# A change to a kernel

A Trainium2 kernel in Tile. Each change is traced through the code before it is run; then its result is given, and at the end why.

## The inputs

From the reference program:

~~~python
kernel_name = 'mk_gnn_preln_d4_gnn_r16_eb39a3'
~~~

The reference program's inputs, by name, type and shape:

~~~text
x: float32 [3125, 64]
src: int32 [100000]
dst: int32 [100000]
edge_attr_32: float32 [100000, 32]
edge_attr_64: float32 [100000, 64]
edge_attr_9: float32 [100000, 9]
edge_type_65: int32 [100000]
L0_gnn_Wq0: float32 [64, 64]
L0_gnn_bq0: float32 [64]
L0_gnn_Wk0: float32 [64, 64]
L0_gnn_bk0: float32 [64]
L0_gnn_Wv0: float32 [64, 64]
L0_gnn_bv0: float32 [64]
L0_gnn_We0: float32 [32, 64]
L0_gnn_Ws0: float32 [64, 64]
L0_gnn_bs0: float32 [64]
L0_gnn_Wq1: float32 [64, 64]
L0_gnn_bq1: float32 [64]
L0_gnn_Wk1: float32 [64, 64]
L0_gnn_bk1: float32 [64]
L0_gnn_Wv1: float32 [64, 64]
L0_gnn_bv1: float32 [64]
L0_gnn_We1: float32 [32, 64]
L0_gnn_Ws1: float32 [64, 64]
L0_gnn_bs1: float32 [64]
L0_gnn_Wq2: float32 [64, 64]
L0_gnn_bq2: float32 [64]
L0_gnn_Wk2: float32 [64, 64]
L0_gnn_bk2: float32 [64]
L0_gnn_Wv2: float32 [64, 64]
L0_gnn_bv2: float32 [64]
L0_gnn_We2: float32 [32, 64]
L0_gnn_Ws2: float32 [64, 64]
L0_gnn_bs2: float32 [64]
L0_gnn_prelu_a: float32 []
L1_gnn_Wq: float32 [64, 128]
L1_gnn_Cqk: float32 [64, 9, 128]
L1_gnn_Cv: float32 [64, 9, 128]
L1_gnn_k_w1: float32 [64, 64]
L1_gnn_k_b1: float32 [64]
L1_gnn_k_w2: float32 [64, 128]
L1_gnn_k_b2: float32 [128]
L1_gnn_v_w1: float32 [64, 64]
L1_gnn_v_b1: float32 [64]
L1_gnn_v_w2: float32 [64, 128]
L1_gnn_v_b2: float32 [128]
L1_gnn_W_out: float32 [128, 64]
L1_gnn_W_self: float32 [64, 64]
L1_gnn_gamma: float32 [64]
L1_gnn_beta: float32 [64]
L2_gnn_w1_l: float32 [64, 64]
L2_gnn_b1: float32 [64]
L2_gnn_w1_r: float32 [64, 64]
L2_gnn_w2_l: float32 [64, 64]
L2_gnn_b2: float32 [64]
L2_gnn_w2_r: float32 [64, 64]
L3_gnn_W: float32 [2, 65, 64, 64]
L3_gnn_root: float32 [2, 64, 64]
L3_gnn_bias: float32 [2, 64]
L3_gnn_res_W: float32 [2, 64, 64]
L3_gnn_res_b: float32 [2, 64]
~~~

## The kernel

This version passes the check below. Parts that the changes do not touch are left out, as marked.

~~~python
import math
from contextlib import ExitStack
import concourse.bass as bass
import concourse.tile as tile
from concourse import mybir
from concourse._compat import with_exitstack
F32 = mybir.dt.float32
BF16 = mybir.dt.bfloat16
I32 = mybir.dt.int32
AF = mybir.ActivationFunctionType
ALU = mybir.AluOpType
AX = mybir.AxisListType
PSUM = bass.MemoryType.PSUM
DRAM = bass.MemoryType.DRAM
P = 128
N = 3125
NP = 125
NT = 25
D = 64
E = 100000
NS = 784
EP = P * NS
G = 16
NG = NS // G
GE = P * G
LASTP = (E - (NG - 1) * GE) // G
LO = 64
HI = 49
QROWS = LO * HI
QX = 128
# ... lines 31 to 36 stand in the diff
def gnn_stack(ctx: ExitStack, tc: tile.TileContext, a: dict, out: bass.AP):
    nc = tc.nc
    V, S, PE, GP = nc.vector, nc.scalar, nc.tensor, nc.gpsimd
    const = ctx.enter_context(tc.tile_pool(name="const", bufs=1))
    node = ctx.enter_context(tc.tile_pool(name="node", bufs=1))
    wts = ctx.enter_context(tc.tile_pool(name="wts", bufs=2))
    dram = ctx.enter_context(tc.tile_pool(name="dram", bufs=1, space=DRAM))
    dcum = ctx.enter_context(tc.tile_pool(name="dcum", bufs=2, space=DRAM))
    def dma(dst, src):
        return nc.sync.dma_start(dst, src)
    def gather(dst, table, idx):
        return GP.indirect_dma_start(
            out=dst, out_offset=None, in_=table,
            in_offset=bass.IndirectOffsetOnAxis(ap=idx, axis=0),
        )
    def bcast_rows(ap, parts):
        n = ap.shape[-1]
        return bass.AP(tensor=ap.tensor, offset=ap.offset, ap=[[0, parts], [1, n]])
    def slots(table, g):
        return table.rearrange("(p j) f -> p j f", p=P)[:, g * G:(g + 1) * G, :]
    diff = const.tile([P, P], I32, name="diff")
    GP.iota(diff, pattern=[[1, P]], base=0, channel_multiplier=-1)
    ident = const.tile([P, P], F32, name="ident")
    V.tensor_scalar(ident, diff, 0.0, None, op0=ALU.is_equal)
    before = const.tile([P, P], F32, name="before")
# ... lines 62 to 67 stand in the diff
    dsti = const.tile([P, NS], I32, name="dsti")
    msgi = const.tile([P, NS], I32, name="msgi")
    wrel = const.tile([P, NS], F32, name="wrel")
    typf = const.tile([P, NS], F32, name="typf")
    same = const.tile([P, NS], F32, name="same")
    reset = const.tile([P, NS], F32, name="reset")
    prevm = const.tile([P, P], F32, name="prevm")
    prevt = const.tile([P, P], F32, name="prevt")
    prevneg = const.tile([P, P], F32, name="prevneg")
    begi = const.tile([NP, NT], I32, name="begi")
    endi = const.tile([NP, NT], I32, name="endi")
    cari = const.tile([NP, NT], I32, name="cari")
    rcnt = const.tile([NP, NT], F32, name="rcnt")
    tab = dram.tile([EP, ROW], F32, name="tab")
# ... lines 82 to 87 stand in the diff
        zeros = kp.tile([P, G, QX], F32, name="zeros")
# ... lines 89 to 96 stand in the diff
        V.tensor_copy(iof, iot)
        keys = {}
        for name, pad in (("dst", N), ("src", 0), ("edge_type_65", 0)):
            t = kp.tile([P, NG, G], I32, name=f"k_{name}")
            V.memset(t[:, NG - 1, :], pad)
            flat = a[name]
            full = flat[0:(NG - 1) * GE].rearrange("(g p j) -> p g j", p=P, j=G)
            for g0 in range(0, NG - 1, 16):
                dma(t[:, g0:g0 + 16, :], full[:, g0:g0 + 16, :])
# ... lines 106 to 108 left out
        dsf = kp.tile([P, NG, G], F32, name="dsf")
        digi = kp.tile([P, NG, G], I32, name="digi")
        lo = kp.tile([P, NG, G], F32, name="lo")
        hi = kp.tile([P, NG, G], F32, name="hi")
        for g0, g1 in ((0, 16), (16, 32), (32, NG)):
            sl = slice(g0, g1)
# ... lines 115 to 126 left out
        ph = pp.tile([HI, LO], F32, name="ph", tag="ph")
# ... lines 128 to 142 left out
        V.tensor_scalar(hexc, hexc, hoff, None, op0=ALU.add)
# ... lines 144 to 146 left out
        base = hexc
        for g in range(NG):
            last = g == NG - 1
            np_, ne = (LASTP, LASTP * G) if last else (P, GE)
            rows = rp.tile([P, G, ROW], F32, name="rows", tag="rows")
# ... lines 152 to 157 left out
            for name, c0, w in (("edge_attr_32", C32, DE), ("edge_attr_64", C64, DF), ("edge_attr_9", C9, DS)):
                src = a[name]
# ... lines 160 to 167 left out
            for j in range(G):
                for s0, s1 in ((0, G // 2), (G // 2, G)):
                    s0 = max(s0, j)
# ... lines 171 to 176 left out
            pt = pp.tile([HI, G, P], BF16, name="pt", tag="pt")
# ... lines 178 to 182 left out
            pb = pp.tile([P, G, LO], F32, name="pb", tag="pb")
            for j in range(G):
                PE.matmul(pb[:, j, :], lhsT=oht[:, j, :], rhs=free[:, j - 1, :] if j else base, start=True, stop=True)
            sel = wp.tile([P, G, LO], F32, name="sel", tag="sel")
# ... lines 187 to 196 left out
            base = free[:, G - 1, :]
# ... lines 198 to 204 left out
    with tc.tile_pool(name="fkey", bufs=1) as kp, tc.tile_pool(name="fwork", bufs=2) as wp, tc.tile_pool(
        name="fps", bufs=1, space=PSUM
    ) as pp:
# ... lines 208 to 214 left out
        V.scalar_tensor_tensor(msgi, srcf, float(R), typf, op0=ALU.mult, op1=ALU.add)
# ... lines 216 to 219 left out
        ps = pp.tile([P, 2, P], F32, name="pfl", tag="pfl")
# ... lines 221 to 229 left out
        for t, src in ((off, offt), (num, cntt)):
            dma(t, src.rearrange("h l -> (h l)")[0:N].rearrange("(p t) -> p t", t=NT))
        V.tensor_scalar(rcnt, num, 1.0, None, op0=ALU.max)
# ... lines 233 to 235 left out
        GP.iota(qi, pattern=[[1, NT]], base=EP, channel_multiplier=NT)
        V.tensor_copy(quo, qi)
        V.tensor_scalar(has, num, 0.0, None, op0=ALU.is_gt)
# ... lines 239 to 245 left out
        V.tensor_scalar(endf, endf, float(EP), None, op0=ALU.add)
# ... lines 247 to 251 left out
        V.tensor_scalar(tmp, rem, 0.0, None, op0=ALU.is_lt)
        V.tensor_sub(quo, quo, tmp)
        V.tensor_scalar(tmp, rem, float(NS), None, op0=ALU.is_ge)
        V.tensor_add(quo, quo, tmp)
        V.tensor_scalar(tmp, quo, float(NS), None, op0=ALU.mult)
        V.tensor_tensor(tmp, off, tmp, op=ALU.is_lt)
        V.scalar_tensor_tensor(quo, quo, float(-P), tmp, op0=ALU.add, op1=ALU.mult)
        V.tensor_scalar(quo, quo, float(P), None, op0=ALU.add)
# ... lines 260 to 264 left out
    def nodes(ap):
        return ap.rearrange("(p t) d -> p t d", t=NT)
    def store_nodes(dst, src):
        for p0, p1 in ((0, 112), (112, NP)):
            dma(dst[p0:p1], src[p0:p1])
    def layernorm_relu():
        with tc.tile_pool(name="ln", bufs=1) as lp:
            st = lp.tile([NP, 3, NT], F32, name="lnst")
            cen = lp.tile([NP, NT, D], F32, name="lncen")
            sq = lp.tile([NP, NT, D], F32, name="lnsq")
            V.tensor_reduce(st[:, 0, :], x, axis=AX.X, op=ALU.add)
            V.tensor_scalar(st[:, 0, :], st[:, 0, :], 1.0 / D, None, op0=ALU.mult)
            V.tensor_sub(cen, x, st[:, 0, :].unsqueeze(2).to_broadcast([NP, NT, D]))
            S.activation(sq, cen, AF.Square)
            V.tensor_reduce(st[:, 1, :], sq, axis=AX.X, op=ALU.add)
            S.activation(st[:, 2, :], st[:, 1, :], AF.Sqrt, bias=eps, scale=1.0 / D)
            V.reciprocal(st[:, 2, :], st[:, 2, :])
            V.tensor_mul(cen, cen, st[:, 2, :].unsqueeze(2).to_broadcast([NP, NT, D]))
            V.tensor_scalar(h, cen, 0.0, None, op0=ALU.max)
    def transposed(pool, pp, src, w, name, rows=None):
        t = pool.tile([rows or w, NT, NP], F32, name=name)
        if rows:
            V.memset(t[w:rows], 1.0)
        for t0 in range(0, NT, 4):
            n = min(4, NT - t0)
            ps = pp.tile([P, 4, P], F32, name="ptr", tag="ptr")
            for i in range(n):
                PE.transpose(ps[:w, i, :NP], src[:, t0 + i, :], ident[:NP, :NP])
            S.copy(t[:w, t0:t0 + n, :], ps[:w, :n, :NP])
        return t
    def spread_queries(pool, qt, qq, group):
        zq = pool.tile([QROWS - N, QX], F32, name="zq")
        V.memset(zq, 0.0)
        dma(qt[N:QROWS, :], zq)
        store_nodes(nodes(qt[0:N, :]), qq)
        for t in range(NT):
            st = GP.indirect_dma_start(
                out=qx[:], out_offset=bass.IndirectOffsetOnAxis(ap=begi[:, t:t + 1], axis=0),
# ... lines 303 to 306 left out
    def load_queries(qg, qt, g):
        if g:
            dma(qg, slots(qx[0:EP, :], g)[:, :, :])
        else:
            gather(qg[:, 0, :], qt[:], dsti[:, 0:1])
            dma(qg[:, 1:, :], slots(qx[0:EP, :], g)[:, 1:, :])
    def fill_queries(qg, prev, g):
        for j in range(G):
            if prev is not None:
                V.scalar_tensor_tensor(qg[:, j, :], prev, same[:, g * G + j:g * G + j + 1], qg[:, j, :],
                                       op0=ALU.mult, op1=ALU.add)
# ... lines 318 to 329 left out
    def edge_softmax(H, VW, group, name):
# ... lines 331 to 335 left out
        with tc.tile_pool(name="sm", bufs=3) as sp:
# ... lines 337 to 341 left out
            for g in range(NG):
# ... lines 343 to 349 left out
                for i in range(H):
                    V.tensor_tensor_scan(mt[:, i, 1:], rs, alpha[:, :, i], mt[:, i, 0:1], op0=ALU.add, op1=ALU.max)
                dw = sp.tile([P, 2, H, G], F32, name="dw")
                V.tensor_add(dw[:, 0], mt[:, :, :G], rs.unsqueeze(1).to_broadcast([P, H, G]))
                V.tensor_sub(dw[:, 0], dw[:, 0], mt[:, :, 1:])
                V.tensor_sub(dw[:, 1], alpha.rearrange("p g h -> p h g"), mt[:, :, 1:])
                S.activation(dw, dw, AF.Exp)
# ... lines 357 to 359 left out
                S.copy(data[:, :, :, VW], w)
                S.copy(data[:, :, :, SW], mt[:, :, 1:].rearrange("p h g -> p g h"))
                for j in range(G):
                    if prev is not None:
                        if H <= 2:
                            for i in range(H):
                                V.scalar_tensor_tensor(data[:, j, i, :SW], prev[:, i, :SW], dw[:, 0, i, j:j + 1],
                                                       data[:, j, i, :SW], op0=ALU.mult, op1=ALU.add)
                        else:
                            t = sp.tile([P, H, SW], F32, name="dec")
                            V.tensor_mul(t, prev[:, :, :SW], dw[:, 0, :, j:j + 1].to_broadcast([P, H, SW]))
                            V.tensor_add(data[:, j, :, :SW], data[:, j, :, :SW], t)
                    prev = data[:, j]
                mprev = mt
                dma(slots(cum[0:EP, :], g), data.rearrange("p g h w -> p g (h w)"))
            V.tensor_copy(tail, prev)
# ... lines 376 to 382 stand in the diff
                PE.matmul(pm, lhsT=tail[:, i, SW:W].to_broadcast([P, P]), rhs=ident, start=True, stop=True)
                am = cp.tile([P, P], F32, name="am")
                V.tensor_add(am, pm, prevneg)
                V.tensor_reduce(cr[:, i, SW:W], am, axis=AX.X, op=ALU.max)
                V.tensor_scalar(am, am, cr[:, i, SW:W], None, op0=ALU.subtract)
                S.activation(am, am, AF.Exp)
                V.tensor_mul(am, am, prevt)
                pt = pp.tile([P, P], F32, name="pt")
                PE.transpose(pt, am, ident)
                at = cp.tile([P, P], F32, name="at")
                V.tensor_copy(at, pt)
                pv = pp.tile([P, SW], F32, name="pv")
                PE.matmul(pv, lhsT=at, rhs=tail[:, i, :SW], start=True, stop=True)
                V.tensor_copy(cr[:, i, :SW], pv)
            dma(car[0:P, :], cr.rearrange("p h w -> p (h w)"))
    def merged(pool, cum, car, H, VW):
# ... lines 399 to 407 left out
        S.activation(mm, mm, AF.Exp)
        for i, t in enumerate((e, c)):
            for k in range(H):
                V.tensor_mul(t[:, :, k, :SW], t[:, :, k, :SW],
                             mm[:, i, :, k:k + 1].to_broadcast([NP, NT, SW]))
        V.tensor_add(e[:, :, :, :SW], e[:, :, :, :SW], c[:, :, :, :SW])
        V.tensor_scalar(mx, e[:, :, :, VW], 1e-16, None, op0=ALU.add)
        V.reciprocal(mx, mx)
        o = pool.tile([NP, NT, H, VW], F32, name="osm")
# ... lines 417 to 423 stand in the diff
            zr = sp.tile([1, D], F32, name="zr", bufs=1)
            V.memset(zr, 0.0)
# ... lines 426 to 431 stand in the diff
                if weight is not None:
                    V.tensor_mul(m, m, weight[:, g * G:(g + 1) * G].unsqueeze(2).to_broadcast([P, G, D]))
                for j in range(G):
                    if prev is not None:
                        V.scalar_tensor_tensor(m[:, j, :], prev, same[:, g * G + j:g * G + j + 1], m[:, j, :],
                                               op0=ALU.mult, op1=ALU.add)
                    prev = m[:, j, :]
                dma(slots(cum[0:EP, :], g), m)
            pv = pp.tile([P, D], F32, name="pv")
            PE.matmul(pv, lhsT=prevm, rhs=prev, start=True, stop=True)
            cr = sp.tile([P, D], F32, name="cr", bufs=1)
            V.tensor_copy(cr, pv)
            dma(car[0:P, :], cr)
        e, c = end_rows(pool, cum, car, D)
        V.tensor_add(e, e, c)
        return e
    dma(x, nodes(a["x"]))
# ... lines 449 to 455 stand in the diff
        qt = dram.tile([QROWS, QX], F32, name=f"qt{l}")
        skip = wts.tile([NP, NT, D], F32, name="skip", tag="skip")
        wed = wts.tile([H * DE, D], F32, name="wed", tag="wed")
        V.memset(wed, 0.0)
        for i in range(H):
            dma(wed[i * DE:(i + 1) * DE, i * C:(i + 1) * C], w["We"][:, i * C:(i + 1) * C])
        with tc.tile_pool(name="tn", bufs=1) as tp, tc.tile_pool(name="tnp", bufs=2, space=PSUM) as pp:
            wa = tp.tile([D + 1, 3 * D + QW], F32, name="wa")
            qc = 2 * D
            for nm, c0 in (("k", 0), ("v", D), ("q", qc), ("s", qc + QW)):
                dma(wa[:D, c0:c0 + D], w[f"W{nm}"])
                dma(wa[D:D + 1, c0:c0 + D], w[f"b{nm}"].rearrange("(o d) -> o d", o=1))
            we = tp.tile([DE, D], F32, name="we")
            dma(we, w["We"])
            pe = pp.tile([D, DE], F32, name="pwt", tag="pwt", bufs=1)
            PE.transpose(pe, we, ident[:DE, :DE])
            web = tp.tile([D, H * DE], F32, name="web")
            V.memset(web, 0.0)
            for i in range(H):
                V.tensor_copy(web[i * C:(i + 1) * C, i * DE:(i + 1) * DE], pe[i * C:(i + 1) * C, :])
            pq = pp.tile([D, D + 1], F32, name="pq", tag="pwt", bufs=1)
            PE.transpose(pq, wa[:, qc:qc + D], ident[:D + 1, :D + 1])
            wqt = tp.tile([D, D + 1], F32, name="wqt")
            V.tensor_copy(wqt, pq)
            pw = pp.tile([D + 1, H * DE], F32, name="pw", tag="pwt", bufs=1)
            PE.matmul(pw, lhsT=wqt, rhs=web, start=True, stop=True)
            V.tensor_copy(wa[:, qc + D:qc + QW], pw)
            hT = transposed(tp, pp, h, D, "hT", D + 1)
            kv = tp.tile([NP, NT, 2 * D], F32, name="kv")
            qq = tp.tile([NP, NT, QX], F32, name="qq")
            if QW < QX:
                V.memset(qq[:, :, QW:], 0.0)
            for t in range(NT):
                ps = pp.tile([NP, 3 * D + QW], F32, name="pn", tag="pn")
                PE.matmul(ps, lhsT=hT[:, t, :], rhs=wa, start=True, stop=True)
                V.tensor_copy(kv[:, t, :], ps[:, :qc])
                S.mul(qq[:, t, :QW], ps[:, qc:qc + QW], 1.0 / math.sqrt(C))
                V.tensor_copy(skip[:, t, :], ps[:, qc + QW:])
            store_nodes(nodes(kvt[:]), kv)
            spread_queries(tp, qt, qq, f"q{l}")
# ... lines 496 to 501 stand in the diff
                dma(ea, slots(tab, g)[:, :, C32:C32 + DE])
                load_queries(qg, qt, g)
                for j in range(G):
                    s = g * G + j
                    gather(kvg[:, j, :], kvt[:], srci[:, s:s + 1])
                prevq[0] = fill_queries(qg, prevq[0], g)
                prod = ep.tile([P, G, H, C + DE], F32, name="prod", bufs=2)
                eab = ea.unsqueeze(2).to_broadcast([P, G, H, DE])
                V.tensor_mul(prod[:, :, :, :C], qg[:, :, :D].rearrange("p g (h c) -> p g h c", h=H),
                             kvg[:, :, :D].rearrange("p g (h c) -> p g h c", h=H))
                V.tensor_mul(prod[:, :, :, C:], qg[:, :, D:QW].rearrange("p g (h c) -> p g h c", h=H), eab)
                alpha = ep.tile([P, G, H], F32, name="alpha", bufs=2)
                V.tensor_reduce(alpha, prod, axis=AX.X, op=ALU.add)
                def fill(data, wgt):
                    V.tensor_mul(data[:, :, :, :C], kvg[:, :, D:].rearrange("p g (h c) -> p g h c", h=H),
                                 wgt.unsqueeze(3).to_broadcast([P, G, H, C]))
                    V.tensor_mul(data[:, :, :, C:C + DE], eab, wgt.unsqueeze(3).to_broadcast([P, G, H, DE]))
                return alpha, fill
            cum, car, tail = edge_softmax(H, C + DE, group, f"t{l}")
        carries(car, tail, H, C + DE)
        with tc.tile_pool(name="tf", bufs=1) as fp, tc.tile_pool(name="tfp", bufs=2, space=PSUM) as pp:
            o = merged(fp, cum, car, H, C + DE)
            oe = fp.tile([NP, NT, H * DE], F32, name="oe")
            S.copy(oe.rearrange("p t (h c) -> p t h c", h=H), o[:, :, :, C:])
            oT = transposed(fp, pp, oe, H * DE, "oT")
            V.tensor_add(skip.rearrange("p t (h c) -> p t h c", h=H), skip.rearrange("p t (h c) -> p t h c", h=H),
                         o[:, :, :, :C])
            for t0 in range(0, NT, 5):
                ps = pp.tile([NP, 5, D], F32, name="pn", tag="pn")
                for i in range(5):
                    PE.matmul(ps[:, i, :], lhsT=oT[:, t0 + i, :], rhs=wed, start=True, stop=True)
                V.tensor_add(h[:, t0:t0 + 5, :], skip[:, t0:t0 + 5, :], ps)
            if l < 2:
                neg = fp.tile([NP, NT, D], F32, name="neg")
                V.tensor_scalar(neg, h, 0.0, slope, op0=ALU.min, op1=ALU.mult)
# ... lines 537 to 545 stand in the diff
        first, last = dstf[:, 0:1], dstf[:, NS - 1:NS]
        isf = kp.tile([P, NS], F32, name="isf", tag="rfwd")
        V.tensor_scalar(isf, dstf, first, None, op0=ALU.is_equal)
        isl = kp.tile([P, NS], F32, name="isl", tag="rbwd")
        V.tensor_scalar(isl, dstf, last, None, op0=ALU.is_equal)
        ends = kp.tile([P, 2, R], F32, name="ends")
        yield
        for r in range(R):
            for i, m in enumerate((isl, isf)):
                t = wp.tile([P, NS], F32, name="fscr", tag="rmask")
                V.scalar_tensor_tensor(t, typf, float(r), m, op0=ALU.is_equal, op1=ALU.mult,
                                       accum_out=ends[:, i, r:r + 1])
            if r % 3 == 2:
                yield
        pc = pp.tile([P, 2, R], F32, name="pc", tag="pe")
        PE.matmul(pc[:, 0, :], lhsT=prevm, rhs=ends[:, 0, :], start=True, stop=True)
        PE.matmul(pc[:, 1, :], lhsT=prevt, rhs=ends[:, 1, :], start=True, stop=True)
        cin = kp.tile([P, 2, R], F32, name="cin")
        V.tensor_copy(cin, pc)
        link = kp.tile([P, NS + 1], F32, name="link")
        V.memset(link[:, 0:1], 1.0)
        V.tensor_copy(link[:, 1:NS], same[:, 1:])
        V.memset(link[:, NS:], 1.0)
        fs, bs = link[:, :NS], link[:, 1:]
        cnt = wrel
        V.memset(cnt, 2.0)
        yield
        for r in range(R):
            m = wp.tile([P, NS], F32, name="rmask", tag="rmask")
            V.tensor_scalar(m, typf, float(r), None, op0=ALU.is_equal)
            f = wp.tile([P, NS], F32, name="rfwd", tag="rfwd")
            V.tensor_tensor_scan(f, fs, m, cin[:, 0, r:r + 1], op0=ALU.mult, op1=ALU.add)
            b = wp.tile([P, NS], F32, name="rbwd", tag="rbwd")
            V.tensor_tensor_scan(b[:, ::-1], bs[:, ::-1], m[:, ::-1], cin[:, 1, r:r + 1], op0=ALU.mult, op1=ALU.add)
            V.tensor_add(f, f, b)
            V.copy_predicated(cnt, m.bitcast(I32), f)
            yield
# ... lines 583 to 599 stand in the diff
                ps = pp.tile([NP, OV + D], F32, name="pn", tag="pn")
                PE.matmul(ps, lhsT=hT[:, t, :], rhs=wa, start=True, stop=True)
                S.copy(qq[:, t, :], ps[:, :OV])
# ... lines 603 to 684 stand in the diff
                def fill(data, wgt):
                    V.tensor_mul(data[:, :, :, :DQ], kvg[:, :, OV:].rearrange("p g (h c) -> p g h c", h=H),
# ... lines 687 to 694 stand in the diff
            dma(wo, w["W_out"])
            o = merged(fp, cum, car, H, DQ)
            oT = transposed(fp, pp, o.rearrange("p t h c -> p t (h c)"), OV, "oT")
            for t0 in range(0, NT, 5):
                ps = pp.tile([NP, 5, D], F32, name="pn", tag="pn")
                for i in range(5):
                    PE.matmul(ps[:, i, :], lhsT=oT[:, t0 + i, :], rhs=wo, start=True, stop=True)
                V.tensor_add(own[:, t0:t0 + 5, :], own[:, t0:t0 + 5, :], ps)
            part = fp.tile([NP, 2, D], F32, name="part")
            stat = fp.tile([NP, 2, D], F32, name="stat")
            gb = fp.tile([NP, 2, D], F32, name="gb")
            dma(gb[:, 0, :], bcast_rows(w["gamma"], NP))
            dma(gb[:, 1, :], bcast_rows(w["beta"], NP))
            sq = fp.tile([NP, NT, D], F32, name="sq")
            for i, t in enumerate((own, sq)):
                if i:
                    S.activation(sq, own, AF.Square)
                V.tensor_reduce(part[:, i, :], t.rearrange("p t d -> p d t"), axis=AX.X, op=ALU.add)
                ps = pp.tile([NP, D], F32, name="pst", tag="pst", bufs=1)
                PE.matmul(ps, lhsT=ones[:NP, :NP], rhs=part[:, i, :], start=True, stop=True)
                if not i:
                    S.mul(stat[:, 0, :], ps, 1.0 / N)
                    V.tensor_sub(own, own, stat[:, 0, :].unsqueeze(1).to_broadcast([NP, NT, D]))
                else:
                    S.activation(stat[:, 1, :], ps, AF.Sqrt, bias=eps, scale=1.0 / N)
            V.reciprocal(stat[:, 1, :], stat[:, 1, :])
            V.tensor_mul(stat[:, 1, :], stat[:, 1, :], gb[:, 0, :])
            V.tensor_mul(own, own, stat[:, 1, :].unsqueeze(1).to_broadcast([NP, NT, D]))
            V.tensor_add(own, own, gb[:, 1, :].unsqueeze(1).to_broadcast([NP, NT, D]))
# ... lines 724 to 730 stand in the diff
            wl = fp.tile([2 * D, D], F32, name="wl")
            bb = fp.tile([NP, D], F32, name="bb")
# ... lines 733 to 739 stand in the diff
            mT = transposed(fp, pp, mh, 2 * D, "mT")
            for t0 in range(0, NT, 5):
                ps = pp.tile([NP, 5, D], F32, name="pn", tag="pn")
                for i in range(5):
                    PE.matmul(ps[:, i, :], lhsT=mT[:, t0 + i, :], rhs=wl, start=True, stop=True)
                V.tensor_add(h[:, t0:t0 + 5, :], ps, bb.unsqueeze(1).to_broadcast([NP, 5, D]))
            if l == 1:
                V.tensor_scalar(h, h, 0.0, None, op0=ALU.max)
# ... lines 748 to 755 stand in the diff
            own = fp.tile([NP, NT, D], F32, name="own")
            res = fp.tile([NP, NT, D], F32, name="res")
            with tc.tile_pool(name="rw", bufs=1) as rp:
                wr = rp.tile([D, R, D], F32, name="wr")
                dma(wr, a["L3_gnn_W"][l].rearrange("r d k -> d r k"))
                wo = rp.tile([D, 2 * D], F32, name="wo")
                dma(wo[:, :D], a["L3_gnn_root"][l])
                dma(wo[:, D:], a["L3_gnn_res_W"][l])
                bb = rp.tile([NP, 2 * D], F32, name="bb")
                dma(bb[:, :D], bcast_rows(a["L3_gnn_bias"][l], NP))
                dma(bb[:, D:], bcast_rows(a["L3_gnn_res_b"][l], NP))
                hT = transposed(rp, pp, h, D, "hT")
                for t in range(NT):
                    ps = pp.tile([NP, 2 * D], F32, name="po", tag="pn")
                    PE.matmul(ps, lhsT=hT[:, t, :], rhs=wo, start=True, stop=True)
                    V.tensor_add(own[:, t, :], ps[:, :D], bb[:, :D])
                    V.tensor_add(res[:, t, :], ps[:, D:], bb[:, D:])
                    xs = rp.tile([NP, R * D], F32, name="xs", bufs=3)
                    for k, r0 in enumerate(range(0, R, 8)):
                        n = min(8, R - r0) * D
                        pm = pp.tile([NP, 8 * D], F32, name="pm", bufs=3)
                        PE.matmul(pm[:, :n], lhsT=hT[:, t, :], rhs=wr[:, r0:r0 + n // D, :].rearrange("d r k -> d (r k)"),
                                  start=True, stop=True)
                        if k % 2:
                            S.copy(xs[:, r0 * D:r0 * D + n], pm[:, :n])
# ... lines 781 to 784 left out
            agg = edge_sum(fp, xw.rearrange("n (r k) -> (n r) k", r=R), msgi, f"r{l}", weight=wrel)
# ... lines 786 to 818 left out
~~~

## The check

Each version is built for the chip and then run in the instruction-level simulator with its race detector on. The run must end, and the outputs must be finite and agree with the reference within bounds. A version can fail by a data race, a semaphore race, a deadlock, NaN or inf, wrong values, a read of memory that it has not written, or a refusal by the build. The simulator fills memory that was never written with NaN and refuses most reads of bytes that still belong to an earlier tile. Tile gives a tile its slot at its first write; tiles of one tag take their slots in the order in which the code first writes them, while other ready work may be reordered; a deadlock over slots is found when the kernel is built.

## Change 1, to the kernel above

~~~diff
--- before.py
+++ after.py
@@ -31,6 +31,7 @@
 DE, DS, DF = 32, 9, 64
 C32, C64, C9, CK = 0, 32, 96, 105
 ROW = 108
+OV = 128
 R = 65
 BIG = 1.0e30
 @with_exitstack
@@ -62,6 +63,8 @@
     V.tensor_scalar(before, diff, 0.0, None, op0=ALU.is_gt)
     after = const.tile([P, P], F32, name="after")
     V.tensor_scalar(after, diff, 0.0, None, op0=ALU.is_lt)
+    identb = const.tile([P, P], BF16, name="identb")
+    V.tensor_copy(identb, ident)
     ones = const.tile([P, P], F32, name="ones")
     V.memset(ones, 1.0)
     srci = const.tile([P, NS], I32, name="srci")
@@ -82,6 +85,8 @@
     qx = dram.tile([EP + N, QX], F32, name="qx")
     offt = dram.tile([HI, LO], F32, name="offt")
     cntt = dram.tile([HI, LO], F32, name="cntt")
+    wt = dram.tile([EP, 2 * OV], F32, name="wt")
+    sht = dram.tile([NS, 3 * DS, P], BF16, name="sht")
     with tc.tile_pool(name="skey", bufs=1) as kp, tc.tile_pool(name="swork", bufs=2) as wp, tc.tile_pool(
         name="srow", bufs=3
     ) as rp, tc.tile_pool(name="sps", bufs=1, space=PSUM) as pp:
@@ -89,8 +94,6 @@
         V.memset(zeros, 0.0)
         onesr = kp.tile([P, LO], F32, name="onesr")
         V.memset(onesr, 1.0)
-        identb = kp.tile([P, P], BF16, name="identb")
-        V.tensor_copy(identb, ident)
         iot = kp.tile([P, LO], I32, name="iot")
         GP.iota(iot, pattern=[[1, LO]], base=0, channel_multiplier=0)
         iof = kp.tile([P, LO], F32, name="iof")
@@ -376,7 +379,7 @@
         return cum, car, tail
     def carries(car, tail, H, VW):
         W, SW = VW + 2, VW + 1
-        with tc.tile_pool(name="cr", bufs=2) as cp, tc.tile_pool(name="crp", bufs=2, space=PSUM) as pp:
+        with tc.tile_pool(name="cr", bufs=2) as cp, tc.tile_pool(name="crp", bufs=1, space=PSUM) as pp:
             cr = cp.tile([P, H, W], F32, name="cr", bufs=1)
             for i in range(H):
                 pm = pp.tile([P, P], F32, name="pm")
@@ -417,7 +420,7 @@
         for k in range(H):
             V.tensor_mul(o[:, :, k, :], e[:, :, k, :VW], mx[:, :, k:k + 1].to_broadcast([NP, NT, VW]))
         return o
-    def edge_sum(pool, table, idx, name, weight=None):
+    def edge_sum(pool, table, idx, name, weight=None, beside=iter(())):
         cum = dcum.tile([EP + 1, D], F32, name=f"cum_{name}", tag="cum")
         car = dram.tile([P + 1, D], F32, name=f"car_{name}")
         with tc.tile_pool(name="es", bufs=3) as sp, tc.tile_pool(name="esp", bufs=1, space=PSUM) as pp:
@@ -426,6 +429,7 @@
             zero_row(cum, car, zr)
             prev = None
             for g in range(NG):
+                next(beside, None)
                 m = sp.tile([P, G, D], F32, name="msg", bufs=4)
                 for j in range(G):
                     gather(m[:, j, :], table, idx[:, g * G + j:g * G + j + 1])
@@ -449,7 +453,75 @@
     layernorm_relu()
     slope = node.tile([NP, 1], F32, name="slope")
     dma(slope, bcast_rows(a["L0_gnn_prelu_a"], NP))
-    def transformer(l, H, C):
+    def edge_weights(cp, ep, pp):
+        w1 = cp.tile([P, P], F32, name="w1")
+        b1 = cp.tile([P, 1], F32, name="b1")
+        w2 = cp.tile([P, OV], F32, name="w2")
+        b2 = cp.tile([3, 2, OV], F32, name="b2")
+        for i, nm in enumerate(("k", "v")):
+            for k in range(2):
+                dma(w1[k * D:(k + 1) * D, i * D:(i + 1) * D], a[f"L1_gnn_{nm}_w1"])
+            dma(b1[i * D:(i + 1) * D, :], a[f"L1_gnn_{nm}_b1"].rearrange("(d o) -> d o", o=1))
+            dma(w2[i * D:(i + 1) * D, :], a[f"L1_gnn_{nm}_w2"])
+            dma(b2[:, i, :], bcast_rows(a[f"L1_gnn_{nm}_b2"], 3))
+        parts = [cp.tile([3, 2, OV], BF16, name=f"b2p{k}") for k in range(3)]
+        acc = cp.tile([3, 2, OV], F32, name="b2acc")
+        for k, t in enumerate(parts):
+            V.tensor_copy(t, b2)
+            if k < 2:
+                V.tensor_sub(b2, b2, t)
+        V.tensor_scalar(acc, parts[0], ident[:3, 0:1], None, op0=ALU.mult)
+        for k in (1, 2):
+            V.scalar_tensor_tensor(acc, parts[k], ident[:3, k:k + 1], acc, op0=ALU.mult, op1=ALU.add)
+        b2r = cp.tile([3, 2, OV], BF16, name="b2r")
+        V.tensor_copy(b2r, acc)
+        one3 = cp.tile([3, P], BF16, name="one3")
+        V.memset(one3, 1.0)
+        rows = sht.rearrange("t k p -> (t k) p")
+        for s0 in range(0, NS, 8):
+            ef = ep.tile([P, 8, DF + DS], F32, name="ef")
+            dma(ef, tab.rearrange("(p j) f -> p j f", p=P)[:, s0:s0 + 8, C64:C64 + DF + DS])
+            pe = pp.tile([P, 4, P], F32, name="pe", tag="pe")
+            for i in range(4):
+                e2 = ep.tile([P, 2, DF], F32, name="e2")
+                S.copy(e2, ef[:, 2 * i:2 * i + 2, :DF])
+                PE.transpose(pe[:, i, :], e2.rearrange("p a f -> p (a f)"), ident)
+            eT = ep.tile([P, 4, P], F32, name="eT")
+            S.copy(eT, pe)
+            hid = ep.tile([P, 2, 4, P], F32, name="hid")
+            for k in range(2):
+                ph = pp.tile([P, 4, P], F32, name="ph")
+                PE.matmul(ph, lhsT=w1[k * D:(k + 1) * D, :], rhs=eT[k * D:(k + 1) * D], start=True, stop=True)
+                S.activation(hid[:, k], ph, AF.Relu, bias=b1)
+            yield
+            sh = ef[:, :, DF:]
+            s3 = ep.tile([P, 8, 3, DS], BF16, name="s3")
+            rest = ep.tile([P, 2, 8, DS], F32, name="srest")
+            S.copy(s3[:, :, 0, :], sh)
+            V.tensor_sub(rest[:, 0], sh, s3[:, :, 0, :])
+            S.copy(s3[:, :, 1, :], rest[:, 0])
+            V.tensor_sub(rest[:, 1], rest[:, 0], s3[:, :, 1, :])
+            S.copy(s3[:, :, 2, :], rest[:, 1])
+            pst = pp.tile([4 * 3 * DS, 2, P], BF16, name="pst", tag="pe")
+            for q in range(2):
+                PE.transpose(pst[:, q, :], s3[:, 4 * q:4 * q + 4].rearrange("p j k s -> p (j k s)"), identb)
+            sT = ep.tile([4 * 3 * DS, 2, P], BF16, name="sT")
+            S.copy(sT, pst)
+            for q in range(2):
+                t0 = (s0 + 4 * q) * 3 * DS
+                dma(rows[t0:t0 + 4 * 3 * DS, :], sT[:, q, :])
+            wo = ep.tile([P, 8, 2 * OV], F32, name="wo")
+            for i in range(4):
+                pw = pp.tile([P, 2, 2, OV], F32, name="pw")
+                for k in range(2):
+                    PE.matmul(pw[:, k], lhsT=one3, rhs=b2r, start=True, stop=False)
+                    for m in range(2):
+                        PE.matmul(pw[:, k, m, :], lhsT=hid[m * D:(m + 1) * D, k, i, :], rhs=w2[m * D:(m + 1) * D, :],
+                                  start=False, stop=(m == 1))
+                S.copy(wo[:, 2 * i:2 * i + 2, :], pw.rearrange("p k m o -> p k (m o)"))
+            dma(wt.rearrange("(p j) f -> p j f", p=P)[:, s0:s0 + 8, :], wo)
+            yield
+    def transformer(l, H, C, weights):
         w = {k: a[f"L0_gnn_{k}{l}"] for k in ("Wq", "bq", "Wk", "bk", "Wv", "bv", "We", "Ws", "bs")}
         QW = D + H * DE
         kvt = dram.tile([N, 2 * D], F32, name=f"kvt{l}")
@@ -496,6 +568,8 @@
         with tc.tile_pool(name="te", bufs=3) as ep:
             prevq = [None]
             def group(g):
+                for _ in range(1 if g % 3 else 2):
+                    next(weights, None)
                 kvg = ep.tile([P, G, 2 * D], F32, name="kvg")
                 qg = ep.tile([P, G, QX], F32, name="qg")
                 ea = ep.tile([P, G, DE], F32, name="ea")
@@ -537,9 +611,15 @@
                 V.scalar_tensor_tensor(h, h, 0.0, neg, op0=ALU.max, op1=ALU.add)
             else:
                 V.tensor_add(x, x, h)
-    transformer(0, 2, 32)
-    transformer(1, 2, 32)
-    transformer(2, 1, 64)
+    with tc.tile_pool(name="ewc", bufs=1) as ewc, tc.tile_pool(name="ew", bufs=2) as ew, tc.tile_pool(
+        name="ewp", bufs=1, space=PSUM
+    ) as ewp:
+        weights = edge_weights(ewc, ew, ewp)
+        transformer(0, 2, 32, weights)
+        transformer(1, 2, 32, weights)
+        transformer(2, 1, 64, weights)
+        for _ in weights:
+            pass
     def relation_counts(kp, wp, pp):
         dstf = kp.tile([P, NS], F32, name="rdst", tag="rmask")
         V.tensor_copy(dstf, dsti)
@@ -583,17 +663,17 @@
         V.tensor_scalar(cnt, cnt, -1.0, None, op0=ALU.add)
         V.reciprocal(cnt, cnt)
     def tensor_field():
-        H, DQ, OV = 8, 16, 128
-        w = {k: a[f"L1_gnn_{k}"] for k in ("Wq", "Cqk", "Cv", "k_w1", "k_b1", "k_w2", "k_b2", "v_w1", "v_b1", "v_w2",
-                                           "v_b2", "W_out", "W_self", "gamma", "beta")}
+        H, DQ = 8, 16
+        w = {k: a[f"L1_gnn_{k}"] for k in ("Wq", "Cqk", "Cv", "W_out", "W_self", "gamma", "beta")}
         qt = dram.tile([QROWS, QX], F32, name="qtf")
-        xt = dram.tile([N, D], F32, name="xtf")
+        xt = dram.tile([N, 2 * D], F32, name="xtf")
         own = wts.tile([NP, NT, D], F32, name="own", tag="skip")
         with tc.tile_pool(name="fn", bufs=1) as tp, tc.tile_pool(name="fnp", bufs=2, space=PSUM) as pp:
             wa = tp.tile([D, OV + D], F32, name="wa")
             dma(wa[:, :OV], w["Wq"])
             dma(wa[:, OV:], w["W_self"])
-            dma(nodes(xt[:]), h)
+            for i in range(2):
+                dma(nodes(xt[:])[:, :, i * D:(i + 1) * D], h)
             hT = transposed(tp, pp, h, D, "hT")
             qq = tp.tile([NP, NT, OV], F32, name="qq")
             for t in range(NT):
@@ -603,82 +683,66 @@
                 V.tensor_copy(own[:, t, :], ps[:, OV:])
             spread_queries(tp, qt, qq, "qf")
         with tc.tile_pool(name="fw", bufs=1) as cp, tc.tile_pool(name="fe", bufs=2) as ep, tc.tile_pool(
-            name="fpz", bufs=2, space=PSUM
-        ) as pz, tc.tile_pool(name="fp1", bufs=1, space=PSUM) as p1:
-            cc = cp.tile([P, 4, 2 * OV], F32, name="cc")
-            ch = cp.tile([D, 2 * OV], F32, name="ch")
+            name="fps", bufs=2, space=PSUM
+        ) as pp:
+            cc = cp.tile([P, 5, 2 * OV], F32, name="cc")
             for i, nm in enumerate(("Cqk", "Cv")):
                 o = slice(i * OV, (i + 1) * OV)
                 for k in range(2):
-                    dma(cc[k * D:(k + 1) * D, :, o], w[nm].rearrange("d s o -> d s o")[:, k:8:2, :])
-                dma(ch[:, o], w[nm][:, 8, :])
-            w1 = cp.tile([P, P], F32, name="w1")
-            b1 = cp.tile([P, 1], F32, name="b1")
-            w2 = cp.tile([P, 2 * OV], F32, name="w2")
-            V.memset(w2, 0.0)
-            b2 = cp.tile([P, 2 * OV], F32, name="b2")
-            for i, nm in enumerate(("k", "v")):
-                for k in range(2):
-                    dma(w1[k * D:(k + 1) * D, i * D:(i + 1) * D], w[f"{nm}_w1"])
-                dma(b1[i * D:(i + 1) * D, :], w[f"{nm}_b1"].rearrange("(d o) -> d o", o=1))
-                dma(w2[i * D:(i + 1) * D, i * OV:(i + 1) * OV], w[f"{nm}_w2"])
-                dma(b2[:, i * OV:(i + 1) * OV], bcast_rows(w[f"{nm}_b2"], P))
+                    dma(cc[k * D:(k + 1) * D, :4, o], w[nm].rearrange("d s o -> d s o")[:, k:8:2, :])
+                    dma(cc[k * D:(k + 1) * D, 4, o], w[nm][:, 8, :])
+            K3 = 3 * DS
+            want = cp.tile([K3, 5, 2, D], I32, name="want")
+            GP.iota(want, pattern=[[2, 5], [1, 2], [0, D]], base=0, channel_multiplier=0)
+            V.memset(want[:, 4], DS - 1)
+            wantf = cp.tile([K3, 5, 2, D], F32, name="wantf")
+            V.tensor_copy(wantf, want)
+            ki = cp.tile([K3, 1], I32, name="ki")
+            GP.iota(ki, pattern=[[0, 1]], base=0, channel_multiplier=1)
+            kf = cp.tile([K3, 3], F32, name="kf")
+            V.tensor_copy(kf[:, 0:1], ki)
+            for i in range(2):
+                V.tensor_scalar(kf[:, i + 1:i + 2], kf[:, i:i + 1], float(DS), float(-DS), op0=ALU.is_ge, op1=ALU.mult)
+                V.tensor_add(kf[:, i + 1:i + 2], kf[:, i + 1:i + 2], kf[:, i:i + 1])
+            sel = cp.tile([K3, 5, 2 * D], BF16, name="sel")
+            V.tensor_scalar(sel, wantf.rearrange("k c h d -> k c (h d)"), kf[:, 2:3], None, op0=ALU.is_equal)
             prevq = [None]
-            counting = relation_counts(cp, cp, p1)
             def group(g):
-                for _ in range(2):
-                    next(counting, None)
-                xg = ep.tile([P, G, D], F32, name="xg")
+                xg = ep.tile([P, G, 2 * D], F32, name="xg")
                 qg = ep.tile([P, G, OV], F32, name="qg")
-                ef = ep.tile([P, G, DF + DS], F32, name="ef")
-                dma(ef, slots(tab, g)[:, :, C64:C64 + DF + DS])
+                kvg = ep.tile([P, G, 2 * OV], F32, name="kvg")
+                sh = ep.tile([K3, G, P], BF16, name="sh")
+                dma(sh, sht[g * G:(g + 1) * G].rearrange("t k p -> k t p"))
+                dma(kvg, slots(wt, g))
                 load_queries(qg, qt, g)
                 for j in range(G):
                     s = g * G + j
                     gather(xg[:, j, :], xt[:], srci[:, s:s + 1])
                 prevq[0] = fill_queries(qg, prevq[0], g)
-                kvg = ep.tile([P, G, 2 * OV], F32, name="kvg")
-                for b in range(2):
-                    pe = p1.tile([P, 4, P], F32, name="pe")
+                for j0 in range(0, G, 4):
+                    px = pp.tile([P, 4, P], F32, name="px")
                     for i in range(4):
-                        e2 = ep.tile([P, 2, DF], F32, name="e2")
-                        S.copy(e2, ef[:, b * 8 + 2 * i:b * 8 + 2 * i + 2, :DF])
-                        PE.transpose(pe[:, i, :], e2.rearrange("p a f -> p (a f)"), ident)
-                    eT = ep.tile([P, 4, P], F32, name="eT")
-                    S.copy(eT, pe)
-                    hid = ep.tile([P, 2, 4, P], F32, name="hid")
-                    for k in range(2):
-                        ph = p1.tile([P, 4, P], F32, name="ph")
-                        PE.matmul(ph, lhsT=w1[k * D:(k + 1) * D, :], rhs=eT[k * D:(k + 1) * D], start=True, stop=True)
-                        S.activation(hid[:, k], ph, AF.Relu, bias=b1)
-                    for q in range(2):
-                        j0 = b * 8 + q * 4
-                        z = ep.tile([P, 4, DS, D], F32, name="z")
-                        V.tensor_mul(z, xg[:, j0:j0 + 4, :].unsqueeze(2).to_broadcast([P, 4, DS, D]),
-                                     ef[:, j0:j0 + 4, DF:].unsqueeze(3).to_broadcast([P, 4, DS, D]))
-                        pzh = p1.tile([D, 4, P], F32, name="pzh")
-                        for i in range(4):
-                            PE.transpose(pzh[:, i, :], z[:, i, 8, :], ident)
-                        zh = ep.tile([D, 4, P], F32, name="zh")
-                        S.copy(zh, pzh)
-                        for i2 in range(2):
-                            pa = pz.tile([P, 2, 2 * OV], F32, name="pa", bufs=2)
-                            pw = pz.tile([P, 2, 2 * OV], F32, name="pw", bufs=1)
-                            for i1 in range(2):
-                                i = 2 * i2 + i1
-                                pt = pz.tile([P, 4, P], F32, name="pt", bufs=2)
-                                for c in range(4):
-                                    PE.transpose(pt[:, c, :], z[:, i, 2 * c:2 * c + 2, :].rearrange("p s d -> p (s d)"),
-                                                 ident)
-                                zT = ep.tile([P, 4, P], F32, name="zT")
-                                S.copy(zT, pt)
-                                for c in range(4):
-                                    PE.matmul(pa[:, i1, :], lhsT=zT[:, c, :], rhs=cc[:, c, :], start=(c == 0), stop=False)
-                                PE.matmul(pa[:, i1, :], lhsT=zh[:, i, :], rhs=ch, start=False, stop=True)
-                                PE.matmul(pw[:, i1, :], lhsT=hid[:, i1, q * 2 + i2, :], rhs=w2, start=True, stop=True)
-                            we = ep.tile([P, 2, 2 * OV], F32, name="we")
-                            V.tensor_add(we, pw, b2.unsqueeze(1).to_broadcast([P, 2, 2 * OV]))
-                            V.tensor_mul(kvg[:, j0 + 2 * i2:j0 + 2 * i2 + 2, :], we, pa)
+                        PE.transpose(px[:, i, :], xg[:, j0 + i, :], ident)
+                    xT = ep.tile([P, 4, P], F32, name="xT")
+                    S.copy(xT, px)
+                    zT = []
+                    for c in range(5):
+                        pb = pp.tile([P, 4, P], F32, name="pb", bufs=3)
+                        PE.matmul(pb, lhsT=sel[:, c, :], rhs=sh[:, j0:j0 + 4, :], start=True, stop=True)
+                        z = ep.tile([P, 4, P], F32, name="zT", bufs=8)
+                        V.tensor_mul(z, xT, pb)
+                        zT.append(z)
+                    pa = [pp.tile([P, 2, 2 * OV], F32, name="pa", bufs=3) for _ in range(2)]
+                    for i in range(4):
+                        for c in range(4):
+                            PE.matmul(pa[i // 2][:, i % 2, :], lhsT=zT[c][:, i, :], rhs=cc[:, c, :], start=(c == 0),
+                                      stop=False)
+                    for i in (0, 2, 1, 3):
+                        k = slice(i // 2 * D, (i // 2 + 1) * D)
+                        PE.matmul(pa[i // 2][:, i % 2, :], lhsT=zT[4][k, i, :], rhs=cc[k, 4, :], start=False, stop=True)
+                    for i2 in range(2):
+                        kv = kvg[:, j0 + 2 * i2:j0 + 2 * i2 + 2, :]
+                        V.tensor_mul(kv, kv, pa[i2])
                 V.tensor_mul(kvg[:, :, :OV], qg, kvg[:, :, :OV])
                 alpha = ep.tile([P, G, H], F32, name="alpha")
                 V.tensor_reduce(alpha, kvg[:, :, :OV].rearrange("p g (h c) -> p g h c", h=H), axis=AX.X, op=ALU.add)
@@ -687,8 +751,6 @@
                                  wgt.unsqueeze(3).to_broadcast([P, G, H, DQ]))
                 return alpha, fill
             cum, car, tail = edge_softmax(H, DQ, group, "tf")
-            for _ in counting:
-                pass
         carries(car, tail, H, DQ)
         with tc.tile_pool(name="ff", bufs=1) as fp, tc.tile_pool(name="ffp", bufs=2, space=PSUM) as pp:
             wo = fp.tile([OV, D], F32, name="wo")
@@ -724,7 +786,7 @@
             V.tensor_add(x, x, own)
     layernorm_relu()
     tensor_field()
-    def sage(l):
+    def sage(l, beside):
         ht = dram.tile([N, D], F32, name=f"ht{l}")
         dma(nodes(ht[:]), h)
         with tc.tile_pool(name="sg", bufs=1) as fp, tc.tile_pool(name="sgp", bufs=2, space=PSUM) as pp:
@@ -733,7 +795,7 @@
             dma(wl[:D, :], a[f"L2_gnn_w{l}_l"])
             dma(wl[D:, :], a[f"L2_gnn_w{l}_r"])
             dma(bb, bcast_rows(a[f"L2_gnn_b{l}"], NP))
-            agg = edge_sum(fp, ht[:], srci, f"s{l}")
+            agg = edge_sum(fp, ht[:], srci, f"s{l}", beside=beside)
             mh = fp.tile([NP, NT, 2 * D], F32, name="mh")
             V.tensor_mul(mh[:, :, :D], agg, rcnt.unsqueeze(2).to_broadcast([NP, NT, D]))
             S.copy(mh[:, :, D:], h)
@@ -748,8 +810,12 @@
             else:
                 V.tensor_add(x, x, h)
     layernorm_relu()
-    sage(1)
-    sage(2)
+    with tc.tile_pool(name="rc", bufs=1) as rc, tc.tile_pool(name="rcp", bufs=1, space=PSUM) as rcp:
+        counting = relation_counts(rc, rc, rcp)
+        sage(1, counting)
+        sage(2, counting)
+        for _ in counting:
+            pass
     def rgcn(l):
         xw = dram.tile([N, R * D], F32, name=f"xw{l}")
         with tc.tile_pool(name="rg", bufs=1) as fp, tc.tile_pool(name="rgp", bufs=2, space=PSUM) as pp:
~~~

### Trace

1. Hunks in diff order.
- `OV = 128` becomes global; `identb` moves to `const`; new DRAM tiles `wt` [EP,256] fp32 and `sht` [NS,27,128] bf16.
- `carries`: PSUM pool `crp` goes from bufs 2 to 1.
- `edge_sum` advances a generator `beside` once per group.
- New generator `edge_weights`: PSUM tags `pe` (shared with `pst`), `ph`, `pw` in `ewp` (bufs 1); writes `sht`, `wt`.
- `transformer` advances `weights` inside `group`; `ewc`, `ew`, `ewp` stay open over all three calls.
- `tensor_field`: `xt` doubled to 128 columns, `cc` has 5 slabs, new `sel`; PSUM tags `px` (2), `pb` (3), `pa` (3); new matmul loops.
- `sage` takes `beside`; `relation_counts` runs in `rc`, `rcp` beside `sage`.

2. `identb`: written by `V.tensor_copy(identb, ident)` after `ident`, in `const`, ahead of the sort stage and of `edge_weights`. Both readers find it written.

3. PSUM banks during the transformers. `ewp`: `pe` 4·128·4 = 2048 B, `ph` 2048 B, `pw` 2·2·128·4 = 2048 B: 3 banks. `tnp`: `pwt` 1, `ptr` 2, `pn` (192+128)·4 = 1280 B ×2: 5. Total 8, fits exactly. `crp`: 3 tags × 1 + 3 = 6. `tfp`: 4 + 3 = 7. In `tensor_field`: 2+3+3 = 8; `crp` opens after that pool closes. In `sage`: `rcp` 1, `sgp` 4, `esp` 1. No overflow.

4. Generator count. 98 trips × 2 yields = 196. Per transformer g = 0..48: 17 multiples of 3 give 2 steps, 32 give 1: 66, ×3 = 198. The trailing `for _ in weights` drains anything left, so `wt` and `sht` are fully traced before `tensor_field` reads them.

5. Bias split. `parts[0..2]` hold the bf16 pieces of `b2`; `ident[:3, k:k + 1]` puts part k on partition k; `b2r` holds them exactly. `lhsT=one3` [3,128], `rhs=b2r` [3,256] sums to the fp32 bias. Both bf16, output 256 columns: legal.

6. Tag `pe` with one slot: `pe` is written, read by `S.copy(eT, pe)`, released; `pst` then takes the slot, and `S.copy(sT, pst)` releases it before the next trip's `pe`. `pst` is [108,2,128] bf16: unit step, even runs, aligned words. Rows: s0 = 0 gives 0..107 and 108..215; s0 = 776, q = 1 gives 780·27 = 21060..21167, and 784·27 = 21168. In bounds.

7. `pw` accumulation flags, one bank. k = 0: bias matmul with `start=True` clears the bank's bits and writes columns 0..255; m = 0 adds on 0..127, m = 1 on 128..255. k = 1: `start=True` clears bits again, but the k = 0 group is finished and its data stay; columns 256..511 follow the same pattern. The flags are sound. Slot order: `eT` rows k·64 of slab i hold slot 2i+k, and `wo[:, 2 * i:2 * i + 2]` matches.

8. `pw` row tiles. For m = 0, `lhsT=hid[0:64, k, i, :]` and `rhs=w2[0:64]` start at partition 0; for m = 1 both start at partition 64. These are two row tiles of the same 64-row tiling, issued back to back, both writing all 128 partitions of the one bank of `pw`. Does anything order them? The Trainium skill, page "PSUM — Partial Sum Buffer", states that different row tiles may not access one bank at the same time, that software must synchronise them, and that such a pair raises the collision error even though matmuls start and finish in program order. Tile gives two TensorE instructions queue order only, which does not cover row tiles. Between m = 0 and m = 1 no other engine's instruction touches `pw`, the columns are disjoint, and no wait is written. The old code avoided this with the block-diagonal `w2` and K = 128. The neighbouring `ph` pair differs: one slot, so k = 1 waits for `S.activation(hid[:, k], ph, ...)` of k = 0. The `pw` pair is an unordered bank conflict, on the second step of the generator, in transformer 0, g = 0 (two steps, as 0 % 3 = 0).

9. `sel` and `cc`. `want[k,c,h,d]` = 2c+h, slab 4 set to 8. `kf[:, 2]` = k mod 9 (k = 26 → 17 → 8). `pb` row (h,d) sums the three parts of sh[2c+h]. `cc` rows k·64 slab c hold s = k+2c; slab 4 holds s = 8 in both halves. `xT` rows (h,d) hold x twice through the doubled `xt`. Layouts agree. `zT` needs 5 live tiles of 8 slots; `pa` 2 of 3: the next trip's second `pa` waits for `V.tensor_mul(kv, kv, pa[i2])`, which needs only earlier work. No slot cycle.

10. `pa` flags. `pa[0]` is 2·256·4 = 2048 B, one bank. i = 0: c = 0 `start=True`, columns 0..255, c = 1..3 add. i = 1: c = 0 `start=True` clears bits over the whole bank on all four quadrants, then sets 256..511. i = 2, 3 do the same in `pa[1]`. The tail loop `for i in (0, 2, 1, 3)` has `start=False`: i = 0 finds bits clear on columns 0..255 and overwrites the sum of s = 0..7 with the s = 8 term; i = 2 likewise; i = 1 and 3 add correctly. The Trainium skill, same page, describes exactly this for two groups open in one bank and quadrant. On the chip every even slot's `kvg` factor is then wrong and finite. The tail's row tiles are safe: `i // 2` picks both the row half and the tile, so rows 0 go to `pa[0]`, rows 64 to `pa[1]`.

11. `relation_counts(rc, rc, rcp)`. The old call was `(cp, cp, p1)` with `cp` at bufs 1; `rc` has bufs 1 too. Tags: `dstf` (rmask) is last read by `isl`, before `fscr`; `isf`, `isl` are last read at r = 64, before `rfwd`, `rbwd` are written. Yields: 1+21+1+65 = 88 ≤ 98 steps, plus the drain. Outside `relation_counts`, `wrel` is read only in `rgcn`, afterwards.

12. SBUF. `ew` per buffer: 2336+512+2048+4096+448+576+512+8192 ≈ 18.3 KiB, ×2 ≈ 37 KiB beside the transformer pools. The `edge_softmax` and `merged` allocations are partly left out, so the total cannot be formed. `fe`: xg 16, qg 16, kvg 32, sh 8, xT 4, zT 16 KiB, about 92 KiB, near the old size.

13. Weighing. A pass is ruled out: step 10's fault is there on every schedule. Step 8 comes earlier in the program, in the first group of transformer 0, and is present on every schedule, since the two row-tile matmuls are adjacent in the queue with no wait. With the race detector on, the `pw` bank conflict should be met first; should it go unflagged, the `pa` fault of step 10 follows. The forecast is the bank conflict.

Verdict before the run: it fails with a data race (chance of passing: 3 in 100).

### Result

The version failed with a data race.

~~~text
PsumBankConflict: PSUM bank conflict (core 0): PE WRITE(pw_9570) and the earlier PE WRITE(pw_9570) both use PSUM bank 2, partitions 0-31, and nothing orders them: the earlier instruction is PE instruction #6328 and engine PE is only synchronized with PE instructions through #6318. PSUM collision: two Tensor Engine matmuls from different row tiles (stationary operands at SBUF partitions 0 and 64, tiling mode 64x128) write the same PSUM bank quadrant (partitions 0-127 and 0-127) without ordering. The PE array runs different row tiles of one tiling mode concurrently; on trn2 this is NRT error 1004 (PSUM_COLLISION) at 4 or more fp32 columns per matmul and silently wrong sums at 1-2 columns.
Prior Instruction I-9572 :  PE Matmult wait:S[DMAHW3_49]>=576 out=[dt.float32@pw_9570_set:[[512, 128], [1, 128]]] in=[dt.float32@w2_9503_set:[[128, 64], [1, 128]], dt.float32@hid_9548_set:[[1024, 64], [1, 128]]] start_tensor_calc=False stop_tensor_calc=False tile_size=(64, 128) tile_position=(0, 0)  update:S[PE_49]++1
Current Instruction I-9573 :  PE Matmult wait:S[DMAHW0_49]>=592 out=[dt.float32@pw_9570_set+128:[[512, 128], [1, 128]]] in=[dt.float32@w2_9503_set+8192:[[128, 64], [1, 128]], dt.float32@hid_9548_set+65536:[[1024, 64], [1, 128]]] start_tensor_calc=False stop_tensor_calc=True tile_size=(64, 128) tile_position=(64, 0)  update:S[PE_49]++1
~~~

## Trying a fix

Step 8 found the reported fault: I-9572 (m = 0, partition 0) and I-9573 (m = 1, partition 64) write `pw_9570` in bank 2. One full-height matmul over a block-diagonal `w2` removes the pair; separate banks would make nine beside `tnp`. Step 10's `pa` clearing is repaired by closing each group before the next start.

~~~diff
--- before.py
+++ after.py
@@ -457,5 +457,6 @@
         w1 = cp.tile([P, P], F32, name="w1")
         b1 = cp.tile([P, 1], F32, name="b1")
-        w2 = cp.tile([P, OV], F32, name="w2")
+        w2 = cp.tile([P, 2, OV], F32, name="w2")
+        V.memset(w2, 0.0)
         b2 = cp.tile([3, 2, OV], F32, name="b2")
         for i, nm in enumerate(("k", "v")):
@@ -463,5 +464,5 @@
                 dma(w1[k * D:(k + 1) * D, i * D:(i + 1) * D], a[f"L1_gnn_{nm}_w1"])
             dma(b1[i * D:(i + 1) * D, :], a[f"L1_gnn_{nm}_b1"].rearrange("(d o) -> d o", o=1))
-            dma(w2[i * D:(i + 1) * D, :], a[f"L1_gnn_{nm}_w2"])
+            dma(w2[i * D:(i + 1) * D, i, :], a[f"L1_gnn_{nm}_w2"])
             dma(b2[:, i, :], bcast_rows(a[f"L1_gnn_{nm}_b2"], 3))
         parts = [cp.tile([3, 2, OV], BF16, name=f"b2p{k}") for k in range(3)]
@@ -516,7 +517,5 @@
                 for k in range(2):
                     PE.matmul(pw[:, k], lhsT=one3, rhs=b2r, start=True, stop=False)
-                    for m in range(2):
-                        PE.matmul(pw[:, k, m, :], lhsT=hid[m * D:(m + 1) * D, k, i, :], rhs=w2[m * D:(m + 1) * D, :],
-                                  start=False, stop=(m == 1))
+                    PE.matmul(pw[:, k], lhsT=hid[:, k, i, :], rhs=w2, start=False, stop=True)
                 S.copy(wo[:, 2 * i:2 * i + 2, :], pw.rearrange("p k m o -> p k (m o)"))
             dma(wt.rearrange("(p j) f -> p j f", p=P)[:, s0:s0 + 8, :], wo)
@@ -738,5 +737,4 @@
                             PE.matmul(pa[i // 2][:, i % 2, :], lhsT=zT[c][:, i, :], rhs=cc[:, c, :], start=(c == 0),
                                       stop=False)
-                    for i in (0, 2, 1, 3):
                         k = slice(i // 2 * D, (i // 2 + 1) * D)
                         PE.matmul(pa[i // 2][:, i % 2, :], lhsT=zT[4][k, i, :], rhs=cc[k, 4, :], start=False, stop=True)
~~~

Each `pw` half now gets the bias and one 128-row matmul; the zero blocks keep the two networks apart. Each `pa` group receives its s = 8 term before the next start clears the bank. `w2` grows by 512 bytes per partition, a small space risk, and PSUM stays at eight banks. The tails keep their row halves, each half with its own `pa`. The stages behind the first failure are unrun, which is the main remaining risk. Chance of passing: 85 in 100.

The patched version passed the check.

The run confirms that `pw` is no longer flagged and the outputs agree; the patched version was not run on a chip. It is a cure, with no wait added. It gives up the 64-row halves on `w2` and the order (0, 2, 1, 3) of the `pa` tails. "Nine" holds while `pe` and `ph` keep separate tags. The `pa` edit was never tested alone, so it is not proven needed by a run.

## Why change 1 failed

The rule that decides the case comes from the message and the Trainium skill, page "PSUM — Partial Sum Buffer": different row tiles of one tiling mode must not write one bank quadrant at once, disjoint columns or not. A chip is harmed too: at 128 columns the page gives collision error 1004. Before the change, one 128-row matmul against a block-diagonal `w2` left no such pair, and each `pa` group was closed by its `zh` matmul before the next start.

The trace in hindsight. Step 8 decided it, and it holds. The first result settles step 13's doubt, "should it go unflagged": the detector flags the pair. The build went through, so the 8-bank totals of step 3 fitted and the SBUF total left open in step 12 was no obstacle; the 512 bytes per partition that the patch adds to `w2` fitted too.

Step 10's fault was not run: the first failure came earlier, and the patched version mends both places at once. It passes with every `pa` group closed before the next start, which agrees with step 10 but does not test it alone. The message does not name the trip that step 8 gives.

To carry over. When matmuls of one tiling mode use different row tiles, such as 64-row halves at partitions 0 and 64, check that any two which can run at once write different banks or different 32-partition quadrants, or that something beyond queue order orders them. For the chip, when two accumulation groups interleave in one bank and quadrant, check by the PSUM page that their columns are disjoint and that only the first matmul issued there has `start=True`, or, on trn2, that the region was set to zero first and none has it.
